# A change to a kernel

A Trainium2 kernel in raw Bass. Each change is traced through the code before it is run; then its result is given, and at the end why.

## The inputs

From the reference program:

~~~python
kernel_name = 'mk_adj_preln_d2_adj_256_de66d6'
_drawn_inputs = setup_inputs
def setup_inputs(seed: int = 0):
    np.random.seed(seed)
    _w = jnp.asarray
    def _rec_inputs():
        import jax
        import jax.numpy as jnp
        _gk = jax.random.key(seed)
        x = -0.0005146 + 1 * jax.random.normal(jax.random.fold_in(_gk, 1), (8, 2048, 256), jnp.float32)
        _w = (1.0 + jnp.arange(2048, dtype=jnp.float32)) ** -0.5
        _w = _w / _w.mean()
        _pij = jnp.clip(0.015625 * _w[:, None] * _w[None, :], 0.0, 1.0)
        _a = jax.random.uniform(jax.random.fold_in(_gk, 2), (8, 2048, 2048)) < _pij
        adj = _a.astype(jnp.int32)
        return x, adj
    x, adj = _rec_inputs()
    def _L0_gnn_setup():
        import jax, jax.numpy as jnp
        import numpy as np
        B, N, C, OUT, S = (4, 2048, 256, 256, 25)
        DENSITY = 0.008
        key = jax.random.key(seed)
        kA, kX, kW = jax.random.split(key, 3)
        A = jax.random.bernoulli(kA, DENSITY, (B, N, N)).astype(jnp.int32)
        X = jax.random.normal(kX, (B, N, C), dtype=jnp.float32)
        W = jax.random.normal(kW, (2 * C, OUT), dtype=jnp.float32) * np.float32(1.0 / np.sqrt(2 * C))
        b = jnp.zeros((OUT,), dtype=jnp.float32)
        return {'A': A, 'X': X, 'W': W, 'b': b}
    _L0_gnn_all = _L0_gnn_setup()
    _L0_gnn_in = {k: v for k, v in _L0_gnn_all.items() if k in ('W', 'b', )}
    del _L0_gnn_all
    def _L1_gnn_setup():
        import jax, jax.numpy as jnp
        import numpy as np
        NEG_BIG = -9000000000000000.0
        ALPHA = 0.2
        key = jax.random.key(seed)
        k1, k2, k3, k4 = jax.random.split(key, 4)
        B, N, Fin, Fout = (8, 2048, 256, 256)
        h = jax.random.normal(k1, (B, N, Fin), dtype=jnp.float32)
        adj = jax.random.randint(k2, (B, N, N), 0, 2, dtype=jnp.int32)
        limW = 1.414 * np.sqrt(6.0 / (Fin + Fout))
        W = jax.random.uniform(k3, (Fin, Fout), jnp.float32, -limW, limW)
        lima = 1.414 * np.sqrt(6.0 / (2 * Fout + 1))
        a = jax.random.uniform(k4, (2 * Fout, 1), jnp.float32, -lima, lima)
        return {'h': h, 'adj': adj, 'W': W, 'a': a}
    _L1_gnn_all = _L1_gnn_setup()
    _L1_gnn_in = {k: v for k, v in _L1_gnn_all.items() if k in ('W', 'a', )}
    del _L1_gnn_all
    return {
        "x": x,
        "adj": adj,
        "L0_gnn_W": _L0_gnn_in["W"],
        "L0_gnn_b": _L0_gnn_in["b"],
        "L1_gnn_W": _L1_gnn_in["W"],
        "L1_gnn_a": _L1_gnn_in["a"],
    }
def setup_inputs(seed=0):
    import zlib
    import numpy as np
    out = dict(_drawn_inputs(seed))
    spreads = {'L0_gnn_b': (0.0, 0.1)}
    factors = {}
    for name, (base, spread) in spreads.items():
        noise = np.random.default_rng([zlib.crc32(name.encode()), seed]).standard_normal(out[name].shape)
        drawn = base * np.exp(spread * noise) if base else spread * noise
        out[name] = jnp.asarray(drawn.astype(out[name].dtype))
    for name, factor in factors.items():
        out[name] = (out[name] * factor).astype(out[name].dtype)
    return out
~~~

## The kernel

This version passes the check below. Lines that stand in the diff are not repeated here, as marked.

~~~python
from contextlib import ExitStack
import concourse.bass as bass
from concourse import mybir
P = 128
GRAPHS, NODES, CH = 8, 2048, 256
PICKS = 25
TILES_PER_GRAPH = NODES // P
TILES = GRAPHS * TILES_PER_GRAPH
TABLE_ROWS = NODES + 1
TABLE_GRAPHS = 3
ZERO_RUN = (TABLE_GRAPHS - 1) * TABLE_ROWS * CH // P
ROUNDS = (PICKS + 7) // 8
# ... lines 13 to 21 stand in the diff
CHUNKS = NODES // 512
PHASES = [
# ... lines 24 to 35 stand in the diff
        if end - first == 2:
            body(first, 0, even)
            body(first + 1, 1, odd)
            continue
        with eng.Fori(0, (end - first) // 2) as pair:
            body(pair * 2 + first, 0, even)
            body(pair * 2 + (first + 1), 1, odd)
def wait(eng, sem, count):
    if not isinstance(count, int) or count > 0:
        eng.wait_ge(sem, count)
def hold(eng, sem, count):
    eng.wait_ge(sem, count)
    eng.nop(nofuse=True)
def in_slot(tile, slot):
    return (tile - slot) // 2 + 1
def graph_layers(nc, x, adj, w0, b0, w1, a1, out):
    fp32, bf16 = mybir.dt.float32, mybir.dt.bfloat16
    i32, u32 = mybir.dt.int32, mybir.dt.uint32
    ALU = mybir.AluOpType
    ACT = mybir.ActivationFunctionType
    AX = mybir.AxisListType
    x_rows = x.rearrange("g n c -> (g n) c")
    adj_rows = adj.rearrange("g n m -> (g n) m")
    out_rows = out.rearrange("g n c -> (g n) c")
    table = nc.dram_tensor("table", [TABLE_GRAPHS * TABLE_ROWS, CH], fp32, kind="Internal").ap()
    x1_rows = nc.dram_tensor("x1_rows", [GRAPHS * NODES, CH], fp32, kind="Internal").ap()
    def tile_rows(rows, tile):
        return rows[bass.ds(tile * P, P), :]
    def table_tile(tile):
        graph_slot = tile // TILES_PER_GRAPH % TABLE_GRAPHS
        return table[bass.ds(graph_slot * TABLE_ROWS + tile % TILES_PER_GRAPH * P, P), :]
    with ExitStack() as ctx:
        def sb(name, shape, dt=fp32):
            return ctx.enter_context(nc.sbuf_tensor(name, shape, dt))
        def ps(name, shape, dt=fp32):
            return ctx.enter_context(nc.psum_tensor(name, shape, dt))
        def sem(name):
            return ctx.enter_context(nc.semaphore(name))
        def sem2(name):
            return [sem(f"{name}{i}") for i in range(2)]
        ident = sb("ident", [P, P])
        ident_b = sb("ident_b", [P, P], bf16)
        ones = sb("ones", [P, P])
        byte_w = sb("byte_w", [P, P // GROUP], bf16)
        group_base = sb("group_base", [P, GROUPS])
        group_bits = sb("group_bits", [P, TOP, GROUP], i32)
        group_off = sb("group_off", [P, TOP, GROUP], i32)
        table_base = sb("table_base", [P, 9])
        w0_sb = sb("w0_sb", [P, 4, CH])
        b0_sb = sb("b0_sb", [1, CH])
        w1s = sb("w1s", [P, 2, CH + 1])
        wa = sb("wa", [P, 4])
        w2_bc = sb("w2_bc", [P, 2, P])
        ln_stats = sb("ln_stats", [P, NORM_LEAD, 6])
        ln_mv = sb("ln_mv", [P, NORM_LEAD, 2])
        ln_var = sb("ln_var", [P, NORM_LEAD])
        ln_root = sb("ln_root", [P, NORM_LEAD])
        ln_err = sb("ln_err", [P, NORM_LEAD])
        ln_scale = sb("ln_scale", [P, 2, 2])
        ln_shift = sb("ln_shift", [P, 2, 2])
        first_scale = sb("first_scale", [P, NORM_LEAD])
        first_shift = sb("first_shift", [P, NORM_LEAD])
        x_norm = sb("x_norm", [P, 2, CH])
        h_out = sb("h_out", [P, 2, CH])
        adj_pick = sb("adj_pick", [P, NODES], i32)
        is_nbr = sb("is_nbr", [P, NODES], bf16)
        is_nbr_t = sb("is_nbr_t", [P, TILES_PER_GRAPH, P], bf16)
        group_val = sb("group_val", [P, 2, GROUPS])
        top_val = sb("top_val", [P, TOP])
        top_int = sb("top_int", [P, TOP], i32)
        top_col = sb("top_col", [P, TOP], i32)
        nbr_bits = sb("nbr_bits", [P, TOP, GROUP], i32)
        col_keys = sb("col_keys", [P, TOP, GROUP])
        keys = sb("keys", [P, 2, TOP * GROUP])
        top_keys = sb("top_keys", [P, TOP])
        picks = sb("picks", [P, 2, PICKS], u32)
        rows = sb("rows", [P, 2, PICKS * CH])
        x_upd = sb("x_upd", [P, 2, CH])
        h_upd = sb("h_upd", [P, 2, CH])
        agg = sb("agg", [P, CH])
        ha_t = sb("ha_t", [P, 4, P])
        x1 = sb("x1", [P, 2, CH])
        h2 = sb("h2", [P, CH])
        h2_t = sb("h2_t", [P, 2, P])
        wh = sb("wh", [P, 2 * TILES_PER_GRAPH, CH + 1])
        s1 = sb("s1", [P, 2 * TILES_PER_GRAPH])
        s2 = sb("s2", [P, 2 * NODES])
        adj_att = sb("adj_att", [P, NODES], i32)
# ... lines 124 to 130 stand in the diff
        prob_t = sb("prob_t", [P, CHUNKS, 4, P])
        inv_sum = sb("inv_sum", [P, 1])
        x1_att = sb("x1_att", [P, 2, CH])
        result = sb("result", [P, 2, CH])
        zeros = wh[:].rearrange("p t c -> p (t c)")[:, 0:ZERO_RUN]
        first_x = rows[:, 0, 0:NORM_LEAD * CH].rearrange("p (t c) -> p t c", c=CH)
        first_h = rows[:, 1, 0:NORM_LEAD * CH].rearrange("p (t c) -> p t c", c=CH)
        a_bc, a_prod = e[:, 0, 0:2 * CH], e[:, 0, 2 * CH:3 * CH]
        ident_zero = e[:, 1, 0:P]
        group_base_i = adj_pick[:, 0:GROUPS]
        table_base_i = adj_pick[:, GROUPS:GROUPS + 9]
        update_ps = ps("update_ps", [P, 512])
        y_ps, wh_ps, s2_ps = update_ps[:, 0:CH], update_ps[:, 0:CH + 1], update_ps[:, CH + 128:CH + 256]
        nbr_ps = [ps(f"nbr_ps{i}", [P, 8, P], bf16) for i in range(2)]
        byte_ps = ps("byte_ps", [P, 512])
        pt_ps = [ps(f"pt_ps{i}", [P, 4, P]) for i in range(2)]
        att_ps = ps("att_ps", [P, 512])
        weights_loaded, x_first_loaded = sem("weights_loaded"), [sem(f"x_first_loaded{i}") for i in range(3)]
        pool_made, dve_consts_made, wa_made = sem("pool_made"), sem("dve_consts_made"), sem("wa_made")
        ident_made, first_shift_made = sem("ident_made"), sem("first_shift_made")
        zeros_made, zero_stored = sem("zeros_made"), sem("zero_stored")
        x_norm_loaded, adj_pick_loaded, x_upd_loaded = sem2("x_norm_loaded"), sem("adj_pick_loaded"), sem2("x_upd_loaded")
        h_upd_loaded, adj_att_loaded, x1_att_loaded = sem2("h_upd_loaded"), sem("adj_att_loaded"), sem2("x1_att_loaded")
        rows_loaded = sem2("rows_loaded")
        h_stored, x1_stored, result_stored = sem2("h_stored"), sem2("x1_stored"), sem2("result_stored")
        dve_done = sem("dve_done")
        ln_shift_made, h_made = sem("ln_shift_made"), sem("h_made")
        nbr_made, nbr_ps_made, nbr_t_made, byte_made = sem("nbr_made"), sem("nbr_ps_made"), sem("nbr_t_made"), sem("byte_made")
        vals_made, picks_made = sem("vals_made"), sem("picks_made")
        agg_made, ha_ps_made, ha_t_made, y_made = sem("agg_made"), sem("ha_ps_made"), sem("ha_t_made"), sem("y_made")
        x1_made, h2_made, h2_ps_made, h2_t_made = sem("x1_made"), sem("h2_made"), sem("h2_ps_made"), sem("h2_t_made")
        wh_ps_made, s2_made = sem("wh_ps_made"), sem("s2_made")
        s2_cur_made, mask_made, masked_made = sem("s2_cur_made"), sem("mask_made"), sem("masked_made")
        pre_made, neg_max_made, prob_made = sem("pre_made"), sem("neg_max_made"), sem("prob_made")
        pt_ps_made, pt_made, att_made = sem("pt_ps_made"), sem("pt_made"), sem("att_made")
        result_made = sem("result_made")
        block = ctx.enter_context(nc.Block())
        @block.sync
        def _(sp):
            third = NORM_LEAD // 3
            for i, loaded in enumerate(x_first_loaded):
                sp.dma_start(first_x[:, i * third:(i + 1) * third, :],
                             x_rows[i * third * P:(i + 1) * third * P, :].rearrange("(t p) c -> p t c", p=P)
                             ).then_inc(loaded, 16)
            sp.dma_start(w1s[:, :, 0:CH], w1.rearrange("(k p) o -> p k o", p=P)).then_inc(weights_loaded, 16)
            sp.dma_start(a_bc, a1.rearrange("n a -> a n").broadcast_to([P, 2 * CH])).then_inc(weights_loaded, 16)
            sp.dma_start(w0_sb[:], w0.rearrange("(k p) o -> p k o", p=P)).then_inc(weights_loaded, 16)
            sp.dma_start(b0_sb[:], b0.rearrange("(a n) -> a n", a=1)).then_inc(weights_loaded, 16)
            sp.wait_ge(zeros_made, 1)
            sp.dma_start(table[NODES:TABLE_ROWS, :], zeros[0:1, 0:CH]).then_inc(zero_stored, 16)
            others = table[TABLE_ROWS:TABLE_GRAPHS * TABLE_ROWS, :].rearrange("r c -> (r c)")
            sp.dma_start(others.rearrange("(p f) -> p f", p=P), zeros).then_inc(zero_stored, 16)
            def step(k, slot, stages):
                nrm, upd, att = k + NORM_LEAD, k - UPDATE_LAG, k - ATTEND_LAG
                if "p" in stages:
                    if isinstance(k, int) and k == 0:
                        sp.wait_ge(dve_consts_made, 2)
                    wait(sp, nbr_made, k)
                    sp.dma_start(adj_pick[:], tile_rows(adj_rows, k)).then_inc(adj_pick_loaded, 16)
                if "a" in stages:
                    wait(sp, mask_made, att)
                    sp.dma_start(adj_att[:], tile_rows(adj_rows, att)).then_inc(adj_att_loaded, 16)
                if "u" in stages:
                    wait(sp, x1_made, upd - 1)
                    sp.dma_start(x_upd[:, slot, :], tile_rows(x_rows, upd)).then_inc(x_upd_loaded[slot], 16)
                    wait(sp, ha_ps_made, upd - 1)
                    wait(sp, h_stored[slot], in_slot(upd, slot) * 16)
                    sp.dma_start(h_upd[:, slot, :], table_tile(upd)).then_inc(h_upd_loaded[slot], 16)
                if "a" in stages:
                    wait(sp, result_made, att - 1)
                    wait(sp, x1_stored[slot], in_slot(att, slot) * 16)
                    sp.dma_start(x1_att[:, slot, :], tile_rows(x1_rows, att)).then_inc(x1_att_loaded[slot], 16)
                if "n" in stages:
                    wait(sp, h_made, nrm - 1)
                    sp.dma_start(x_norm[:, slot, :], tile_rows(x_rows, nrm)).then_inc(x_norm_loaded[slot], 16)
            run_steps(sp, step)
            for stored in (*h_stored, *x1_stored, *result_stored):
                sp.wait_ge(stored, TILES // 2 * 16)
            sp.wait_ge(zero_stored, 32)
        @block.gpsimd
        def _(pool):
            pool.memset(ident_zero, 0.0).then_inc(pool_made, 1)
            pool.memset(ones[:], 1.0).then_inc(pool_made, 1)
            pool.memset(byte_w[:], 0.0).then_inc(pool_made, 1)
            pool.iota(group_base_i, [[-GROUPS, GROUPS]], base=GROUPS * GROUPS, channel_multiplier=0).then_inc(pool_made, 1)
            pool.iota(table_base_i, [[0, 3], [TABLE_ROWS, TABLE_GRAPHS]], base=NODES,
                      channel_multiplier=0).then_inc(pool_made, 1)
            pool.iota(group_off[:], [[0, TOP], [1, GROUP]], base=0, channel_multiplier=0).then_inc(pool_made, 1)
            for o in range(GROUP):
                pool.memset(group_bits[:, :, o:o + 1], 1 << (GROUP - 1 - o)).then_inc(pool_made, 1)
            pool.wait_ge(pool_made, 14)
            pool.affine_select(out=ident[:], in_=ident_zero, compare_op=ALU.not_equal, fill=1.0, base=0,
                               pattern=[[-1, P]], channel_multiplier=1).then_inc(pool_made, 1)
            for o in range(GROUP):
                pool.affine_select(out=byte_w[:], in_=byte_w[:], compare_op=ALU.not_equal,
                                   fill=float(1 << (GROUP - 1 - o)), base=-o,
                                   pattern=[[-GROUP, P // GROUP]], channel_multiplier=1).then_inc(pool_made, 1)
                pool.wait_ge(pool_made, 16 + o)
            pool.wait_ge(zero_stored, 32)
            def step(k, slot, stages):
                if "p" in stages:
                    graph = k // TILES_PER_GRAPH
                    for stored in h_stored:
                        pool.wait_ge(stored, (graph + 1) * (TILES_PER_GRAPH // 2 * 16))
                    if isinstance(k, int) and k == 1:
                        for stored in h_stored:
                            pool.wait_ge(stored, NORM_LEAD // 2 * 16)
                    wait(pool, agg_made, k - 1)
                    hold(pool, picks_made, k + 1)
                    for i in range(PICKS):
                        pool.indirect_dma_start(
                            out=rows[:, slot, i * CH:(i + 1) * CH], out_offset=None, in_=table,
                            in_offset=bass.IndirectOffsetOnAxis(ap=picks[:, slot, i:i + 1], axis=0),
                        ).then_inc(rows_loaded[slot], 16)
# ... lines 245 to 283 stand in the diff
            dve.tensor_copy(group_base[:], group_base_i).then_inc(dve_consts_made, 1)
            dve.tensor_copy(table_base[:], table_base_i).then_inc(dve_consts_made, 1)
            dve.tensor_copy(ident_b[:], ident[:]).then_inc(dve_consts_made, 1)
            dve.wait_ge(weights_loaded, 64)
# ... lines 288 to 295 stand in the diff
                                  ALU.mult).then_inc(dve_consts_made, 1)
            dve.wait_ge(zero_stored, 32)
            dve.memset(wh[:, :, CH:CH + 1], 1.0).then_inc(dve_consts_made, 1)
            dve.wait_ge(dve_consts_made, 8)
            def step(k, slot, stages):
                nrm, upd, att, res = k + NORM_LEAD, k - UPDATE_LAG, k - ATTEND_LAG, k - RESULT_LAG
                restart()
                if "p" in stages:
# ... lines 304 to 389 stand in the diff
            act.wait_ge(first_shift_made, 1)
            for tile in range(NORM_LEAD):
                act.activation(first_h[:, tile, :], first_x[:, tile, :], ACT.Relu, bias=first_shift[:, tile:tile + 1],
                               scale=first_scale[:, tile:tile + 1]).then_inc(h_made, 1)
                if tile == TILES_PER_GRAPH:
                    act.wait_ge(zero_stored, 32)
                    for stored in h_stored:
                        act.wait_ge(stored, TILES_PER_GRAPH // 2 * 16)
# ... lines 398 to 404 stand in the diff
                        if half == 0:
# ... lines 406 to 439 stand in the diff
                    act.activation(h2[:], x1[:, slot, :], ACT.Relu, bias=ln_shift[:, slot, 1:2],
                                   scale=ln_scale[:, slot, 1:2]).then_inc(h2_made, 1)
                    act.dma_start(tile_rows(x1_rows, upd), x1[:, slot, :]).then_inc(x1_stored[slot], 16)
                    act.wait_ge(h2_ps_made, upd + 1)
                    wait(act, wh_ps_made, upd)
                    act.activation(h2_t[:].rearrange("p j n -> p (j n)"), update_ps[:, 0:2 * P],
                                   ACT.Copy).then_inc(h2_t_made, 1)
                if "n" in stages:
                    act.wait_ge(ln_shift_made, k + 1)
                    wait(act, h_stored[slot], (in_slot(nrm, slot) - 1) * 16)
                    act.activation(h_out[:, slot, :], x_norm[:, slot, :], ACT.Relu, bias=ln_shift[:, slot, 0:1],
                                   scale=ln_scale[:, slot, 0:1]).then_inc(h_made, 1)
                    act.wait_ge(h_made, nrm + 1)
                    act.dma_start(table_tile(nrm), h_out[:, slot, :]).then_inc(h_stored[slot], 16)
                if "u" in stages:
                    place = upd % (2 * TILES_PER_GRAPH)
                    act.wait_ge(wh_ps_made, upd + 1)
                    act.activation(wh[:, bass.ds(place, 1), 0:CH], wh_ps[:, 0:CH], ACT.Copy)
                    act.activation(s1[:, bass.ds(place, 1)], wh_ps[:, CH:CH + 1], ACT.Copy)
                    act.activation(s2[:, bass.ds(place * P, P)], s2_ps, ACT.Copy).then_inc(s2_made, 1)
            run_steps(act, step)
        @block.tensor
        def _(pe):
            pe.wait_ge(pool_made, 23)
# ... lines 464 to 470 stand in the diff
                        wait(pe, nbr_t_made, (k - 1) * 2 + half + 1)
                        for j in range(8):
                            col = (8 * half + j) * P
                            last = pe.transpose(nbr_ps[half][:, j, :], is_nbr[:, col:col + P], ident_b[:])
                        last.then_inc(nbr_ps_made, 1)
                    wait(pe, vals_made, k)
                    pe.wait_ge(nbr_t_made, k * 2 + 2)
                    width = P // GROUP
                    for j in range(TILES_PER_GRAPH):
# ... lines 480 to 485 stand in the diff
                    pe.wait_ge(agg_made, upd + 1)
                    for j in range(4):
                        half = (h_upd[:, slot, :] if j < 2 else agg[:])[:, j % 2 * P:(j % 2 + 1) * P]
                        last = pe.transpose(update_ps[:, j * P:(j + 1) * P], half, ident[:])
                    last.then_inc(ha_ps_made, 1)
                    pe.wait_ge(ha_t_made, upd + 1)
# ... lines 492 to 521 stand in the diff
                    for j in range(2):
                        last = pe.transpose(update_ps[:, j * P:(j + 1) * P], h2[:, j * P:(j + 1) * P], ident[:])
                    last.then_inc(h2_ps_made, 1)
                    pe.wait_ge(h2_t_made, upd + 1)
                    for j in range(2):
                        pe.matmul(wh_ps, h2_t[:, j, :], w1s[:, j, :], start=j == 0, stop=j == 1)
                    for j in range(2):
                        last = pe.matmul(s2_ps, w2_bc[:, j, :], h2_t[:, j, :], start=j == 0, stop=j == 1)
                    last.then_inc(wh_ps_made, 1)
            run_steps(pe, step)
_INS = ["x", "adj", "L0_gnn_W", "L0_gnn_b", "L1_gnn_W", "L1_gnn_a"]
def kernel(**inputs):
    import numpy as np
    import concourse.bacc as bacc
    from concourse.bass_utils import run_bass_kernel_spmd
    nc = bacc.Bacc("TRN2", target_bir_lowering=False, num_devices=1)
    arrays, args = {}, []
    for name in _INS:
        array = np.ascontiguousarray(inputs[name])
        arrays[name] = array
        args.append(nc.dram_tensor(name, array.shape, mybir.dt.from_np(array.dtype), kind="ExternalInput").ap())
    out = nc.dram_tensor("out", (GRAPHS, NODES, CH), mybir.dt.float32, kind="ExternalOutput").ap()
    graph_layers(nc, *args, out)
    ran = run_bass_kernel_spmd(nc, [arrays], core_ids=[0])
    return ran.results[0]["out"]
~~~

## The check

Each version is built for the chip and then run in the instruction-level simulator with its race detector on. The run must end, and the outputs must be finite and agree with the reference within bounds. A version can fail by a data race, a semaphore race, a deadlock, NaN or inf, wrong values, a read of memory that it has not written, or a refusal by the build. The simulator fills memory that was never written with NaN and refuses most reads of bytes that still belong to an earlier tile.

## Change 1, to the kernel above

~~~diff
--- before.py
+++ after.py
@@ -13,9 +13,12 @@
 GROUP = 8
 GROUPS = NODES // GROUP
 TOP = 8 * ROUNDS
-NORM_LEAD, UPDATE_LAG, ATTEND_LAG, RESULT_LAG = 18, 2, 18, 19
+NORM_LEAD, UPDATE_LAG, ATTEND_LAG, MULTIPLY_LAG, RESULT_LAG = 18, 2, 18, 19, 20
 LN_EPS = 1e-5
 NEWTON_STEPS = 3
+ROOT_PARTS = 2 + 3 * NEWTON_STEPS
+NORM_PARTS = ROOT_PARTS + 3
+KEY_PARTS = 5 + 2 * ROUNDS
 ROOT_GUESS = 0x5F3759DF
 LEAKY_SLOPE = 0.2
 NEG_BIG = -9e15
@@ -24,12 +27,14 @@
     (0, 2, "np", "np"),
     (2, 4, "npu", "npu"),
     (4, 18, "npu", "npu"),
-    (18, 20, "npua", "npuar"),
-    (20, 110, "npuar", "npuar"),
-    (110, 128, "puar", "puar"),
-    (128, 130, "uar", "uar"),
-    (130, 146, "ar", "ar"),
-    (146, 148, "r", ""),
+    (18, 20, "npuca", "npucam"),
+    (20, 22, "npucamr", "npucamr"),
+    (22, 110, "npucamr", "npucamr"),
+    (110, 128, "pucamr", "pucamr"),
+    (128, 130, "ucamr", "ucamr"),
+    (130, 132, "camr", "amr"),
+    (132, 146, "amr", "amr"),
+    (146, 148, "mr", "r"),
 ]
 def run_steps(eng, body):
     for first, end, even, odd in PHASES:
@@ -124,7 +129,6 @@
         off_mask = sb("off_mask", [P, NODES], bf16)
         s2_cur = sb("s2_cur", [P, NODES])
         row_max = sb("row_max", [P, 1])
-        s1_cur = sb("s1_cur", [P, 2])
         e = sb("e", [P, 2, NODES])
         neg_pre = sb("neg_pre", [P, 1])
         neg_max = sb("neg_max", [P, 2])
@@ -245,39 +249,42 @@
             run_steps(pool, step)
         @block.vector
         def _(dve):
-            done = [0]
-            def own(instruction):
+            dones = [0]
+            def done(instruction):
                 instruction.then_inc(dve_done, 1)
-                done[0] += 1
-                dve.wait_ge(dve_done, done[0])
+                dones[0] += 1
+                return dones[0]
+            def after(count):
+                dve.wait_ge(dve_done, count)
             def restart():
+                if dones[0]:
+                    after(dones[0])
                 dve.sem_clear(dve_done)
-                done[0] = 0
-            def largest(top, values):
-                for n in range(ROUNDS):
-                    eight = top[:, 8 * n:8 * n + 8]
-                    own(dve.max(eight, values[:, n % 2, :]))
-                    if n < ROUNDS - 1:
-                        own(dve.match_replace(values[:, 1 - n % 2, :], eight, values[:, n % 2, :], 0.0))
-            def norm_scale(scale, columns):
+                dones[0] = 0
+            def norm_root(part, scale, columns):
                 var, root, err = ln_var[:, columns], ln_root[:, columns], ln_err[:, columns]
-                own(dve.tensor_scalar(var, ln_mv[:, columns, 1], LN_EPS, None, ALU.add))
-                own(dve.tensor_scalar(root.bitcast(i32), var.bitcast(i32), -0.5, float(ROOT_GUESS), ALU.mult, ALU.add))
-                for i in range(NEWTON_STEPS):
-                    own(dve.tensor_tensor(err, root, root, ALU.mult))
-                    own(dve.scalar_tensor_tensor(err, err, -0.5, var, ALU.mult, ALU.mult))
-                    own(dve.scalar_tensor_tensor(scale if i == NEWTON_STEPS - 1 else root, err, 1.5, root,
-                                                 ALU.add, ALU.mult))
+                if part == 0:
+                    return dve.tensor_scalar(var, ln_mv[:, columns, 1], LN_EPS, None, ALU.add)
+                if part == 1:
+                    return dve.tensor_scalar(root.bitcast(i32), var.bitcast(i32), -0.5, float(ROOT_GUESS),
+                                             ALU.mult, ALU.add)
+                if part % 3 == 2:
+                    return dve.tensor_tensor(err, root, root, ALU.mult)
+                if part % 3 == 0:
+                    return dve.scalar_tensor_tensor(err, err, -0.5, var, ALU.mult, ALU.mult)
+                return dve.scalar_tensor_tensor(scale if part == ROOT_PARTS - 1 else root, err, 1.5, root,
+                                                ALU.add, ALU.mult)
             dve.memset(zeros, 0.0).then_inc(zeros_made, 1)
             for tile in range(NORM_LEAD):
                 if tile % (NORM_LEAD // 3) == 0:
                     dve.wait_ge(x_first_loaded[tile // (NORM_LEAD // 3)], 16)
                 last = dve.bn_stats(ln_stats[:, tile, :], first_x[:, tile, :])
-            own(last)
+            after(done(last))
             for tile in range(NORM_LEAD):
                 last = dve.bn_aggr(ln_mv[:, tile, :], ln_stats[:, tile, :])
-            own(last)
-            norm_scale(first_scale[:], slice(0, NORM_LEAD))
+            after(done(last))
+            for part in range(ROOT_PARTS):
+                after(done(norm_root(part, first_scale[:], slice(0, NORM_LEAD))))
             dve.scalar_tensor_tensor(first_shift[:], ln_mv[:, :, 0], -1.0, first_scale[:], ALU.mult,
                                      ALU.mult).then_inc(first_shift_made, 1)
             dve.wait_ge(pool_made, 23)
@@ -288,8 +295,8 @@
             for half in range(2):
                 for k in range(2):
                     n = 2 * half + k
-                    own(dve.tensor_tensor(a_prod, w1s[:, k, 0:CH], a_bc[:, half * CH:(half + 1) * CH], ALU.mult))
-                    own(dve.tensor_reduce(out=wa[:, n:n + 1], in_=a_prod, axis=AX.X, op=ALU.add))
+                    after(done(dve.tensor_tensor(a_prod, w1s[:, k, 0:CH], a_bc[:, half * CH:(half + 1) * CH], ALU.mult)))
+                    after(done(dve.tensor_reduce(out=wa[:, n:n + 1], in_=a_prod, axis=AX.X, op=ALU.add)))
             for k in range(2):
                 dve.tensor_copy(w1s[:, k, CH:CH + 1], wa[:, k:k + 1]).then_inc(dve_consts_made, 1)
                 dve.tensor_scalar(w2_bc[:, k, :], ones[:], wa[:, 2 + k:3 + k], None,
@@ -304,86 +311,133 @@
                     wait(dve, nbr_ps_made, k * 2)
                     dve.wait_ge(adj_pick_loaded, (k + 1) * 16)
                     dve.tensor_scalar(is_nbr[:], adj_pick[:], 0, None, ALU.not_equal).then_inc(nbr_made, 1)
+                if "r" in stages:
+                    dve.wait_ge(att_made, res + 1)
+                    inv = done(dve.reciprocal(inv_sum[:], att_ps[:, CH:CH + 1]))
                 if "a" in stages:
                     dve.wait_ge(adj_att_loaded, (att + 1) * 16)
                     dve.tensor_scalar(off_mask[:], adj_att[:], 0, NEG_BIG, ALU.is_le,
                                       ALU.mult).then_inc(mask_made, 1)
+                if "r" in stages:
+                    dve.wait_ge(x1_att_loaded[slot], in_slot(res, slot) * 16)
+                    wait(dve, result_stored[slot], (in_slot(res, slot) - 1) * 16)
+                    after(inv)
+                    dve.scalar_tensor_tensor(result[:, slot, :], att_ps[:, 0:CH], inv_sum[:], x1_att[:, slot, :],
+                                             ALU.mult, ALU.add).then_inc(result_made, 1)
+                def maximum(part):
+                    quarter = slice(part * CH // 4, (part + 1) * CH // 4)
+                    return dve.tensor_reduce(
+                        out=agg[:, quarter], in_=rows[:, slot, :].rearrange("p (k c) -> p c k", c=CH)[:, quarter, :],
+                        axis=AX.X, op=ALU.max)
+                if "u" in stages:
+                    dve.wait_ge(rows_loaded[slot], in_slot(upd, slot) * (PICKS * 16))
+                    wait(dve, ha_ps_made, upd)
+                    maximum(0)
+                    maximum(1)
+                if "p" in stages:
+                    dve.wait_ge(byte_made, k + 1)
+                    based = done(dve.scalar_tensor_tensor(group_val[:, 1, :], byte_ps[:, 0:GROUPS], 0.0, group_base[:],
+                                                          ALU.is_gt, ALU.mult))
+                if "u" in stages:
+                    maximum(2)
+                if "p" in stages:
+                    after(based)
+                    dve.tensor_tensor(group_val[:, 0, :], group_val[:, 1, :], byte_ps[:, 0:GROUPS],
+                                      ALU.add).then_inc(vals_made, 1)
+                if "u" in stages:
+                    maximum(3).then_inc(agg_made, 1)
+                if "a" in stages:
                     dve.wait_ge(mask_made, att + 1)
                     wait(dve, pt_ps_made, (att - 1) * CHUNKS)
-                    hold(dve, s2_cur_made, att + 1)
+                    if "c" in stages:
+                        dve.wait_ge(s2_cur_made, att + 1)
+                    dve.nop(nofuse=True)
                     dve.tensor_tensor_reduce(out=e[:, slot, :], in0=s2_cur[:], in1=off_mask[:], scale=1.0,
                                              scalar=-3.0e38, op0=ALU.add, op1=ALU.max,
                                              accum_out=row_max[:]).then_inc(masked_made, 1)
-                if "u" in stages:
-                    dve.wait_ge(rows_loaded[slot], in_slot(upd, slot) * (PICKS * 16))
-                    wait(dve, ha_ps_made, upd)
-                    dve.tensor_reduce(out=agg[:], in_=rows[:, slot, :].rearrange("p (k c) -> p c k", c=CH),
-                                      axis=AX.X, op=ALU.max).then_inc(agg_made, 1)
-                if "r" in stages:
-                    dve.wait_ge(att_made, res + 1)
-                    own(dve.reciprocal(inv_sum[:], att_ps[:, CH:CH + 1]))
-                    dve.wait_ge(x1_att_loaded[1 - slot], in_slot(res, 1 - slot) * 16)
-                    wait(dve, result_stored[1 - slot], (in_slot(res, 1 - slot) - 1) * 16)
-                    dve.scalar_tensor_tensor(result[:, 1 - slot, :], att_ps[:, 0:CH], inv_sum[:],
-                                             x1_att[:, 1 - slot, :], ALU.mult, ALU.add).then_inc(result_made, 1)
+                if "p" in stages:
+                    hold(dve, vals_made, k + 1)
+                    for n in range(ROUNDS):
+                        eight = top_val[:, 8 * n:8 * n + 8]
+                        now, then = group_val[:, n % 2, :], group_val[:, 1 - n % 2, :]
+                        grouped = done(dve.max(eight, now))
+                        if n < ROUNDS - 1:
+                            after(grouped)
+                            after(done(dve.match_replace(then, eight, now, 0.0)))
                 if "a" in stages:
                     dve.wait_ge(masked_made, att + 1)
+                    pre = done(dve.tensor_scalar(neg_pre[:], row_max[:], s1[:, bass.ds(att % (2 * TILES_PER_GRAPH), 1)],
+                                                 -1.0, ALU.add, ALU.mult))
                     dve.wait_ge(pre_made, att + 1)
-                    own(dve.tensor_scalar(neg_pre[:], row_max[:], s1_cur[:, slot:slot + 1], -1.0, ALU.add, ALU.mult))
                     dve.scalar_tensor_tensor(e[:, slot, :], e[:, slot, :], LEAKY_SLOPE, e[:, slot, :], ALU.mult, ALU.max)
                     wait(dve, prob_made, att - 1)
+                    after(pre)
                     dve.scalar_tensor_tensor(neg_max[:, slot:slot + 1], neg_pre[:], LEAKY_SLOPE, neg_pre[:], ALU.mult,
                                              ALU.min).then_inc(neg_max_made, 1)
-                if "p" in stages:
-                    dve.wait_ge(byte_made, k + 1)
-                    own(dve.scalar_tensor_tensor(group_val[:, 1, :], byte_ps[:, 0:GROUPS], 0.0, group_base[:],
-                                                 ALU.is_gt, ALU.mult))
-                    dve.tensor_tensor(group_val[:, 0, :], group_val[:, 1, :], byte_ps[:, 0:GROUPS],
-                                      ALU.add).then_inc(vals_made, 1)
-                    hold(dve, vals_made, k + 1)
-                    largest(top_val, group_val)
+                if "n" in stages:
+                    dve.wait_ge(x_norm_loaded[slot], in_slot(nrm - NORM_LEAD, slot) * 16)
+                    stats = done(dve.bn_stats(ln_stats[:, 0, :], x_norm[:, slot, :]))
+                    wait(dve, h_made, nrm - 1)
                 if "u" in stages:
                     dve.wait_ge(y_made, upd + 1)
                     dve.wait_ge(x_upd_loaded[slot], in_slot(upd, slot) * 16)
                     wait(dve, x1_stored[slot], (in_slot(upd, slot) - 1) * 16)
                     dve.scalar_tensor_tensor(x1[:, slot, :], y_ps, 0.0, x_upd[:, slot, :], ALU.max,
                                              ALU.add).then_inc(x1_made, 1)
-                if "n" in stages or "u" in stages:
-                    if "n" in stages:
-                        dve.wait_ge(x_norm_loaded[slot], in_slot(nrm - NORM_LEAD, slot) * 16)
-                        last = dve.bn_stats(ln_stats[:, 0, :], x_norm[:, slot, :])
-                    if "u" in stages:
+                    wait(dve, h2_made, upd - 1)
+                c = slice(0 if "n" in stages else 1, 2 if "u" in stages else 1)
+                last_norm = last_key = 0
+                def norm_part(part):
+                    if part == 0:
+                        if "u" not in stages:
+                            return stats
                         dve.wait_ge(x1_made, upd + 1)
-                        last = dve.bn_stats(ln_stats[:, 1, :], x1[:, slot, :])
-                    own(last)
-                    if "n" in stages:
-                        last = dve.bn_aggr(ln_mv[:, 0, :], ln_stats[:, 0, :])
-                    if "u" in stages:
-                        last = dve.bn_aggr(ln_mv[:, 1, :], ln_stats[:, 1, :])
-                    own(last)
-                    if "n" in stages:
-                        wait(dve, h_made, nrm - 1)
-                    if "u" in stages:
-                        wait(dve, h2_made, upd - 1)
-                    c = slice(0 if "n" in stages else 1, 2 if "u" in stages else 1)
-                    norm_scale(ln_scale[:, slot, c], c)
+                        return done(dve.bn_stats(ln_stats[:, 1, :], x1[:, slot, :]))
+                    after(last_norm)
+                    if part == 1:
+                        if "n" in stages:
+                            last = dve.bn_aggr(ln_mv[:, 0, :], ln_stats[:, 0, :])
+                        if "u" in stages:
+                            last = dve.bn_aggr(ln_mv[:, 1, :], ln_stats[:, 1, :])
+                        return done(last)
+                    if part < NORM_PARTS - 1:
+                        return done(norm_root(part - 2, ln_scale[:, slot, c], c))
                     dve.scalar_tensor_tensor(ln_shift[:, slot, c], ln_mv[:, c, 0], -1.0, ln_scale[:, slot, c],
                                              ALU.mult, ALU.mult).then_inc(ln_shift_made, 1)
-                if "p" in stages:
+                def key_part(part):
                     wide = [P, TOP, GROUP]
-                    own(dve.tensor_copy(top_int[:], top_val[:]))
-                    own(dve.tensor_scalar(top_col[:], top_int[:], 8, 3, ALU.logical_shift_right,
-                                          ALU.logical_shift_left))
-                    own(dve.tensor_tensor(nbr_bits[:], top_int[:].unsqueeze(2).broadcast_to(wide), group_bits[:],
-                                          ALU.bitwise_and))
-                    own(dve.tensor_tensor(col_keys[:], top_col[:].unsqueeze(2).broadcast_to(wide), group_off[:],
-                                          ALU.subtract))
-                    own(dve.scalar_tensor_tensor(keys[:, 0, :], nbr_bits[:].rearrange("p t o -> p (t o)"), 0,
-                                                 col_keys[:].rearrange("p t o -> p (t o)"), ALU.not_equal, ALU.mult))
-                    largest(top_keys, keys)
+                    after(last_key)
+                    if part == 0:
+                        return done(dve.tensor_copy(top_int[:], top_val[:]))
+                    if part == 1:
+                        return done(dve.tensor_scalar(top_col[:], top_int[:], 8, 3, ALU.logical_shift_right,
+                                                      ALU.logical_shift_left))
+                    if part == 2:
+                        return done(dve.tensor_tensor(nbr_bits[:], top_int[:].unsqueeze(2).broadcast_to(wide),
+                                                      group_bits[:], ALU.bitwise_and))
+                    if part == 3:
+                        return done(dve.tensor_tensor(col_keys[:], top_col[:].unsqueeze(2).broadcast_to(wide),
+                                                      group_off[:], ALU.subtract))
+                    if part == 4:
+                        return done(dve.scalar_tensor_tensor(
+                            keys[:, 0, :], nbr_bits[:].rearrange("p t o -> p (t o)"), 0,
+                            col_keys[:].rearrange("p t o -> p (t o)"), ALU.not_equal, ALU.mult))
+                    if part < KEY_PARTS - 1:
+                        n = (part - 5) // 2
+                        eight, now, then = top_keys[:, 8 * n:8 * n + 8], keys[:, n % 2, :], keys[:, 1 - n % 2, :]
+                        if part % 2 == 1:
+                            return done(dve.max(eight, now))
+                        return done(dve.match_replace(then, eight, now, 0.0))
                     dve.tensor_scalar(picks[:, slot, :], top_keys[:, 0:PICKS], -1.0,
                                       table_base[:, bass.ds(k // TILES_PER_GRAPH, 1)], ALU.mult,
                                       ALU.add).then_inc(picks_made, 1)
+                if "p" in stages:
+                    last_key = grouped
+                for part in range(max(NORM_PARTS, KEY_PARTS)):
+                    if part < KEY_PARTS and "p" in stages:
+                        last_key = key_part(part)
+                    if part < NORM_PARTS and ("n" in stages or "u" in stages):
+                        last_norm = norm_part(part)
             run_steps(dve, step)
         @block.scalar
         def _(act):
@@ -398,7 +452,8 @@
                 act.wait_ge(h_made, tile + 1)
                 act.dma_start(table_tile(tile), first_h[:, tile, :]).then_inc(h_stored[tile % 2], 16)
             def step(k, slot, stages):
-                nrm, upd, att, res = k + NORM_LEAD, k - UPDATE_LAG, k - ATTEND_LAG, k - RESULT_LAG
+                nrm, upd, att = k + NORM_LEAD, k - UPDATE_LAG, k - ATTEND_LAG
+                mul, res = k - MULTIPLY_LAG, k - RESULT_LAG
                 if "p" in stages:
                     for half in range(2):
                         act.wait_ge(nbr_ps_made, k * 2 + half + 1)
@@ -406,34 +461,41 @@
                             wait(act, byte_made, k)
                         act.activation(is_nbr_t[:, 8 * half:8 * half + 8, :], nbr_ps[half][:],
                                        ACT.Copy).then_inc(nbr_t_made, 1)
-                if "a" in stages:
+                if "c" in stages:
                     graph = att // TILES_PER_GRAPH
                     act.wait_ge(s2_made, (graph + 1) * TILES_PER_GRAPH)
-                    wait(act, neg_max_made, att - 1)
-                    act.activation(s1_cur[:, slot:slot + 1], s1[:, bass.ds(att % (2 * TILES_PER_GRAPH), 1)], ACT.Copy)
                     wait(act, masked_made, att)
                     act.activation(s2_cur[:], s2[:, bass.ds(graph % 2 * NODES, NODES)],
                                    ACT.Copy).then_inc(s2_cur_made, 1)
-                    act.wait_ge(s2_cur_made, att + 1)
+                def copy_chunk(q):
+                    act.wait_ge(pt_ps_made, mul * CHUNKS + q + 1)
+                    if q == 0:
+                        wait(act, att_made, mul)
+                    act.activation(prob_t[:, q, :, :], pt_ps[q % 2][:], ACT.Copy).then_inc(pt_made, 1)
+                def add_s1():
                     act.wait_ge(masked_made, att + 1)
                     act.activation(e[:, slot, :], e[:, slot, :], ACT.Identity,
-                                   bias=s1_cur[:, slot:slot + 1]).then_inc(pre_made, 1)
+                                   bias=s1[:, bass.ds(att % (2 * TILES_PER_GRAPH), 1)]).then_inc(pre_made, 1)
+                if "r" in stages:
+                    act.wait_ge(result_made, res + 1)
+                    act.dma_start(tile_rows(out_rows, res), result[:, slot, :]).then_inc(result_stored[slot], 16)
+                if "u" not in stages and "a" in stages:
+                    add_s1()
+                if "m" in stages:
+                    for q in range(CHUNKS - 1):
+                        copy_chunk(q)
                 if "u" in stages:
                     act.wait_ge(ha_ps_made, upd + 1)
                     wait(act, y_made, upd)
                     act.activation(ha_t[:].rearrange("p j n -> p (j n)"), update_ps[:], ACT.Copy).then_inc(ha_t_made, 1)
-                if "r" in stages:
-                    act.wait_ge(result_made, res + 1)
-                    act.dma_start(tile_rows(out_rows, res), result[:, 1 - slot, :]).then_inc(result_stored[1 - slot], 16)
+                    if "a" in stages:
+                        add_s1()
+                if "m" in stages:
+                    copy_chunk(CHUNKS - 1)
                 if "a" in stages:
                     act.wait_ge(neg_max_made, att + 1)
                     act.activation(e[:, slot, :], e[:, slot, :], ACT.Exp,
                                    bias=neg_max[:, slot:slot + 1]).then_inc(prob_made, 1)
-                    for q in range(CHUNKS):
-                        act.wait_ge(pt_ps_made, att * CHUNKS + q + 1)
-                        if q == 0:
-                            wait(act, att_made, att)
-                        act.activation(prob_t[:, q, :, :], pt_ps[q % 2][:], ACT.Copy).then_inc(pt_made, 1)
                 if "u" in stages:
                     act.wait_ge(ln_shift_made, k + 1)
                     wait(act, h2_ps_made, upd)
@@ -464,7 +526,7 @@
             pe.wait_ge(weights_loaded, 64)
             pe.wait_ge(dve_consts_made, 8)
             def step(k, slot, stages):
-                upd, att = k - UPDATE_LAG, k - ATTEND_LAG
+                upd, mul = k - UPDATE_LAG, k - MULTIPLY_LAG
                 if "p" in stages:
                     pe.wait_ge(nbr_made, k + 1)
                     for half in range(2):
@@ -480,6 +542,28 @@
                         last = pe.matmul(byte_ps[:, j * width:(j + 1) * width], is_nbr_t[:, j, :], byte_w[:],
                                          start=True, stop=True)
                     last.then_inc(byte_made, 1)
+                def transpose_chunk(q):
+                    wait(pe, pt_made, mul * CHUNKS + q - 1)
+                    for j in range(4):
+                        col = (4 * q + j) * P
+                        last = pe.transpose(pt_ps[q % 2][:, j, :], e[:, 1 - slot, col:col + P], ident[:])
+                    last.then_inc(pt_ps_made, 1)
+                def multiply_chunk(q):
+                    pe.wait_ge(pt_made, mul * CHUNKS + q + 1)
+                    for j in range(4):
+                        node_tile = 4 * q + j
+                        place = mul // TILES_PER_GRAPH % 2 * TILES_PER_GRAPH + node_tile
+                        last = pe.matmul(att_ps[:, 0:CH + 1], prob_t[:, q, j, :], wh[:, bass.ds(place, 1), :],
+                                         start=node_tile == 0, stop=node_tile == TILES_PER_GRAPH - 1)
+                    if q == CHUNKS - 1:
+                        last.then_inc(att_made, 1)
+                if "m" in stages:
+                    pe.wait_ge(prob_made, mul + 1)
+                    transpose_chunk(0)
+                    wait(pe, result_made, mul)
+                    for q in range(1, CHUNKS - 1):
+                        transpose_chunk(q)
+                        multiply_chunk(q - 1)
                 if "u" in stages:
                     wait(pe, s2_made, upd)
                     pe.wait_ge(h_upd_loaded[slot], in_slot(upd, slot) * 16)
@@ -492,30 +576,9 @@
                     for j in range(4):
                         pe.matmul(y_ps, ha_t[:, j, :], w0_sb[:, j, :], start=j == 0, stop=False)
                     pe.matmul(y_ps, ones[0:1, :], b0_sb[:], start=False, stop=True).then_inc(y_made, 1)
-                def transpose_chunk(q):
-                    chunk = att * CHUNKS + q
-                    wait(pe, pt_made, chunk - 1)
-                    for j in range(4):
-                        col = (4 * q + j) * P
-                        last = pe.transpose(pt_ps[q % 2][:, j, :], e[:, slot, col:col + P], ident[:])
-                    last.then_inc(pt_ps_made, 1)
-                def multiply_chunk(q):
-                    pe.wait_ge(pt_made, att * CHUNKS + q + 1)
-                    for j in range(4):
-                        node_tile = 4 * q + j
-                        place = att // TILES_PER_GRAPH % 2 * TILES_PER_GRAPH + node_tile
-                        last = pe.matmul(att_ps[:, 0:CH + 1], prob_t[:, q, j, :], wh[:, bass.ds(place, 1), :],
-                                         start=node_tile == 0, stop=node_tile == TILES_PER_GRAPH - 1)
-                    if q == CHUNKS - 1:
-                        last.then_inc(att_made, 1)
-                if "a" in stages:
-                    pe.wait_ge(prob_made, att + 1)
-                    transpose_chunk(0)
-                    wait(pe, result_made, att)
-                    pe.wait_ge(s2_made, (att // TILES_PER_GRAPH + 1) * TILES_PER_GRAPH)
-                    for q in range(1, CHUNKS):
-                        transpose_chunk(q)
-                        multiply_chunk(q - 1)
+                if "m" in stages:
+                    transpose_chunk(CHUNKS - 1)
+                    multiply_chunk(CHUNKS - 2)
                     multiply_chunk(CHUNKS - 1)
                 if "u" in stages:
                     pe.wait_ge(h2_made, upd + 1)
~~~

### Trace

1. Hunks in order.
 - Constants: MULTIPLY_LAG 19, RESULT_LAG 20, ROOT_PARTS, NORM_PARTS, KEY_PARTS.
 - PHASES: new stages `c` and `m`, and new ranges.
 - SBUF: `s1_cur` is removed.
 - DVE helpers: `own` becomes `done`/`after`; `restart` now waits `dones[0]` before clearing `dve_done`.
 - DVE setup: the same work through `after(done(...))`.
 - DVE step: result is moved up, the aggregate is split into four `maximum` parts, norm and key parts are interleaved; `e`, `s1`, `agg`, `group_val`, `inv_sum`, `result` are touched.
 - ACT: `s2_cur` copy under `c`, `s1` read directly as bias, prob copies one step later, result store in `slot`.
 - PE: transposes and attention matmuls move to `m`, reading `e[:, 1 - slot]`; the `s2_made` wait before them goes.

2. Constants. ROUNDS = (25+7)//8 = 4. ROOT_PARTS = 2+9 = 11, NORM_PARTS = 14, KEY_PARTS = 13. `norm_root` takes part-2 for parts 2..12, that is 0..10; part 13 writes `ln_shift`. Root parts 2,5,8 square, 3,6,9 multiply, 4,7,10 finish; 10 writes `scale`. Key parts 5..11 alternate max (odd) and match_replace (even), n = 0..3; part 12 writes picks. These are the old sequences.

3. Phases and lags. `a` runs k = 18..145, att 0..127. `m` runs 19..146, mul 0..127. `r`: the phase (20, 22) starts at k = 20, res 0, and the last is k = 147, res 127. `c` stops at k = 130, att = 112, graph 7. Does a later tile need another `s2_cur`? Tiles 113..127 are all graph 7, so the copy of k = 130 serves them.

4. The `e` slots. At k = 20 DVE writes e[:,0] for att 2 after `wait(dve, pt_ps_made, (att - 1) * CHUNKS)` = 4, the transposes of tile 0, done by PE at k = 19 from `1 - slot` = 0. PE at k = 20 reads e[:,1] for mul 1 after `prob_made` 2. Slots agree and the waits close them.

5. `wh` with the later multiply. Graph g is last multiplied at k = 16g+34, and ACT overwrites its first place at the same k (upd = 16g+32). ACT first waits `wh_ps_made, upd + 1`, which the PE increments after `multiply_chunk(CHUNKS - 1)` in its queue. The Trainium skill says MATMULs start and complete in program order, so the reads are over. The removed `s2_made` wait: PE waits `prob_made`, whose Exp follows the ACT wait on `s2_made, (graph + 1) * TILES_PER_GRAPH`. Covered transitively.

6. `s1` read by DVE. `pre` reads `s1[...]` after DVE waited `s2_cur_made, att + 1`; the ACT copy behind it follows the `s2_made` wait. After k = 130 the wait for 113 has already been passed, with all 128 tiles made. The place is rewritten 16 steps later. Closed.

7. `att_ps`, the bank shared by PE and DVE. PE's first matmul of mul waits `result_made, mul`; at k = 20 that is 1, from res 0, which DVE does early in the same step after `att_made` 1. DVE reads and PE writes are ordered. `result` and `x1_att` use slot = res % 2, since the lag is 20; SP waits `result_made, att - 1`, tile att-2, before reloading. Closed.

8. Cross-engine cycle within one step, k = 22. PE: p, then m chunks 0..2 need ACT `copy_chunk`, which sits behind `result_made` 3 only. PE u needs `agg_made`, which DVE reaches after `byte_made`, already given. ACT copies 0..2, `ha_t`, then `add_s1` waits `masked_made`, DVE after agg. `copy_chunk(3)` waits for PE's fourth transpose after y. Exp waits `neg_max_made`, DVE after `pre_made`. No cycle here.

9. `dve_done` within a step. Every increment is from DVE and all waits are DVE's own, with counts taken after the clear. `after(based)`, `after(inv)`, `after(pre)` name earlier instructions. The clear comes after `after(dones[0])`, so no increment is in flight.

10. Is the number in that wait right in a loop? `restart` runs while the program is written: `if dones[0]: after(dones[0])` puts a Python integer into the wait. In `eng.Fori` the even body is written once, so its wait holds the count of the body written before it: the last odd body of the previous phase. From the second trip on, the body that ran before it is the loop's own odd body. The written count must not be larger than the one that the odd body leaves.

11. The increments per body, stage set by stage set:
 - `r`: 1 (inv). 
 - `p`: based 1; grouped 4 plus match_replace 3 = 7; key parts 0..11 = 12. Total 20. 
 - `a`: pre 1. 
 - `n`: `stats = done(...)` 1. 
 - norm with `u`: part 0 `done(dve.bn_stats(ln_stats[:, 1, :], ...))` 1, part 1 one, parts 2..12 eleven: 13.
 So npu = 20+1+13 = 34, npucamr = 36, pucamr = 35, amr = 2.

12. The looped phases, meaning those where `end - first` is not 2:
 - (4,18) npu 34, before it (2,4) npu 34: equal. 
 - (22,110) 36, before it (20,22) 36: equal. 
 - (132,146) amr 2, before it (130,132) odd body amr 2: equal. 
 - (110,128) pucamr 35, before it (22,110) npucamr 36: not equal.

13. Following (110,128). Trip 0, even body, k = 110: `dve_done` stands at 36 from k = 109; the wait for 36 passes and it is cleared. k = 111: the wait written is 35, the even body's count, and it passes. The odd body then leaves 35. Trip 1, even body, k = 112: the instruction is still `wait_ge(dve_done, 36)`. The value is 35 and only DVE increments this semaphore in the printed lines; every `done` of k = 111 is already counted. DVE stops.

14. Could a hidden increment supply the 36th? The DVE step is fully printed in the diff; the omitted range 304 to 389 is the hunk itself. In pucamr, `norm_part(0)` has `"u"` in stages, so it makes its own bn_stats only, and the `stats` line stands under `if "n" in stages`. So 35 stands.

15. The consequence: DVE never issues `nbr_made` for k = 112, so PE waits at `nbr_made, k + 1`, ACT at `nbr_ps_made`, and Pool at `picks_made`. All queues stop. The old `own` waited after every instruction and its `restart` had no baked count, so it had no such dependence.

16. Remaining places. `maximum` writes agg quarters of 64 columns; `agg_made` is on the last, in DVE order, and `ha_ps_made, upd` precedes the first. Pool's reuse of `rows` is gated by `agg_made, k - 1`. The `s1` bias on ACT is a [P, 1] operand in SBUF, which the Trainium skill allows as a pointer operand. SBUF use shrinks.

17. Forecast. One fault is found, certain on every schedule: the wait for 36 at k = 112 against a semaphore that holds 35. Steps 4 to 9 and 16 show nothing earlier that fails. The run should hang in the second trip of the phase starting at 110.

Verdict before the run: it deadlocks (chance of passing: 4 in 100).

### Result

The version deadlocked.

~~~text
DeadlockException: Deadlock detected!
simulate(): machine quiescent with 5 timeline(s) still parked — deadlock:
  Core 0: DVE waits for an instruction of its own.
  The program has branches, so an instruction said to be still to come may never run.
  Core 0: DVE is stuck at I-3318 (ISA, kernel.py:262): dve_done (Sem129) is 35 and must be >= 36. DVE I-3335 (Reciprocal, kernel.py:316) adds 1 on each pass of its loop, and DVE is stuck in that loop at I-3318; 109 more instructions would add to it.
  Core 0: PE is stuck at I-7410 (FusedRegOps, just before kernel.py:536): nbr_made (Sem132) is 112 and must be >= 113. DVE I-3331 (TensorScalarPtr, kernel.py:313) adds 1 on each pass of its loop, and DVE is stuck in that loop at I-3318; 1 more instruction would add to it.
  Core 0: PL is stuck at I-1698 (RegisterAlu, just before kernel.py:245): agg_made (Sem138) is 110 and must be >= 111. DVE I-3373 (TensorReduce, kernel.py:329) adds 1 on each pass of its loop, and DVE is stuck in that loop at I-3318; 3 more instructions would add to it.
  Core 0: SP is stuck at I-7244 (FusedRegOps, just before kernel.py:206): result_made (Sem157) is 92 and must be >= 93. DVE I-3355 (TensorScalarPtr, kernel.py:325) adds 1 on each pass of its loop, and DVE is stuck in that loop at I-3318; 9 more instructions would add to it.
  Core 0: ACT is stuck at I-4624 (EventSemaphore, just before kernel.py:462): nbr_ps_made (Sem133) is 224 and must be >= 225. PE I-6310 (Matmult, kernel.py:536) adds 1 on each pass of its loop, and PE is stuck in that loop at I-7410; 3 more instructions would add to it.
~~~

## Trying a fix

Steps 10 to 13 found this fault. The message's `dve_done` at 35 against 36 is the count that `restart` took from npucamr, met again in the second trip of (110, 128); `nbr_made` at 112 dates the stop to k = 112, and the other four engines wait behind DVE.

~~~diff
--- before.py
+++ after.py
@@ -31,5 +31,6 @@
     (20, 22, "npucamr", "npucamr"),
     (22, 110, "npucamr", "npucamr"),
-    (110, 128, "pucamr", "pucamr"),
+    (110, 112, "pucamr", "pucamr"),
+    (112, 128, "pucamr", "pucamr"),
     (128, 130, "ucamr", "ucamr"),
     (130, 132, "camr", "amr"),
~~~

Steps 110 and 111 now stand outside a loop: the first waits for 36, the second for 35. The loop from 112 is written with 35 and its odd body leaves 35, so every trip passes. The other loops already match at 34, 36 and 2. No tile or stage moves. The risk is a fault in the tail from k = 112, which no run has reached, above all where `c` and `u` end. Chance of passing: 88 in 100.

The patched version passed the check.

The patch cures the fault: in every loop the body before it and the loop's own odd body now leave equal counts. The run bears out the forecast, and the tail from k = 112 also passed; the patched version was not run on a chip. No overlap or stage is given up, but steps 110 and 111 are written out. `restart` still takes its count from the body written before, so later changes to `PHASES` must keep that count from being larger than what the loop's own odd body leaves.

## Why change 1 failed

`restart` runs while the program is written, so `after(dones[0])` puts a fixed number into the instruction, counted from the body written just before it. In the even body of a `Fori` it is right on later trips only if the loop's odd body makes as many `done` calls.

Before the change, `own` waited at once, and `restart` carried no count between bodies. A chip would stop too, since the wait is unsatisfiable by the code's own arithmetic (not run there).

The trace in hindsight. The forecast was right, and steps 10 to 13 decided it.

Step 15 is false in "Pool at `picks_made`": Pool meets `wait(pool, agg_made, k - 1)` first, which at k = 112 needs 111 against 110, as the message says.

Step 8 is false in "behind `result_made` 3 only": at k = 22 `copy_chunk` also follows ACT's waits on `nbr_ps_made`, `byte_made`, `s2_made` and `masked_made`, all of which can be met there.

The message confirms DVE, PE and ACT as steps 13 and 15 have them. The patched version keeps the moved `s1` reads, `e` slots and `wh` reads of steps 4 to 6, and the check accepts them.

To carry over. When a semaphore is cleared in every body, and the count of the wait before the clear is a Python number carried over from the body written before, check for each `Fori` that the body before the loop and the loop's own last body make the same number of increments.
